# Replace the token-by-token state scan with a chunked, warm-started scan run after attention, with a convergence check and a repair loop

A Trainium2 kernel in Tile, reviewed for correctness before it was run.

## The reference

~~~python
import numpy as np
import jax
import jax.numpy as jnp
def _softmax(x, axis=-1):
    return jax.nn.softmax(x, axis=axis)
def _gelu(x):
    return jax.nn.gelu(x, approximate=True)
def _silu(x):
    return jax.nn.silu(x)
def _sigmoid(x):
    return jax.nn.sigmoid(x)
def _layernorm(x, axis=-1, eps=1e-05):
    m = jnp.mean(x, axis=axis, keepdims=True)
    v = jnp.var(x, axis=axis, keepdims=True)
    return (x - m) / jnp.sqrt(v + eps)
def _scatter_add(tgt, idx, src, axis=0):
    return tgt.at[idx].add(src)
def _segment_sum(src, seg, n):
    return jax.ops.segment_sum(src, seg, n)
kernel_name = 'mk_xattn_seq_d1_seqx_r2_996935'
def setup_inputs(seed: int=0):
    np.random.seed(seed)
    _w = jnp.asarray
    def _rec_inputs():
        import jax
        import jax.numpy as jnp
        _rk = jax.random.key(seed)
        x = 7.22e-05 + 1 * jax.random.normal(jax.random.fold_in(_rk, 1), (1, 4096, 512), jnp.float32)
        _lenS = 4096 - jax.random.randint(jax.random.fold_in(_rk, 7), (1,), 0, max(1, 4096 // 4) + 1, jnp.int32)
        _lenS2 = 3202 - jax.random.randint(jax.random.fold_in(_rk, 8), (1,), 0, max(1, 3202 // 4) + 1, jnp.int32)
        _ctx_1024P = jax.random.normal(jax.random.fold_in(_rk, 11), (1, 16, 512), jnp.float32)
        _ctx_1024c = jax.random.dirichlet(jax.random.fold_in(_rk, 511), 0.3 * jnp.ones((16,), jnp.float32), (1, 3202))
        _ctx_1024t = jnp.einsum('bsk,bkd->bsd', _ctx_1024c, _ctx_1024P)
        _ctx_1024t = _ctx_1024t * jax.lax.rsqrt(jnp.mean(jnp.square(_ctx_1024t)) + 1e-12) * 0.953939
        ctx_1024 = 4.13588e-05 + 0.999923 * (_ctx_1024t + 0.3 * jax.random.normal(jax.random.fold_in(_rk, 611), (1, 3202, 512), jnp.float32))
        itok_BxS2_4_31999 = jax.random.randint(jax.random.fold_in(_rk, 12), (1, 3202), 4, 16000, jnp.int32)
        _ctxb_2048x64P = jax.random.normal(jax.random.fold_in(_rk, 13), (1, 16, 64), jnp.float32)
        _ctxb_2048x64c = jax.random.dirichlet(jax.random.fold_in(_rk, 513), 0.3 * jnp.ones((16,), jnp.float32), (1, 3202))
        _ctxb_2048x64t = jnp.einsum('bsk,bkd->bsd', _ctxb_2048x64c, _ctxb_2048x64P)
        _ctxb_2048x64t = _ctxb_2048x64t * jax.lax.rsqrt(jnp.mean(jnp.square(_ctxb_2048x64t)) + 1e-12) * 0.953939
        ctxb_2048x64 = 0.50053 + 0.288505 * (_ctxb_2048x64t + 0.3 * jax.random.normal(jax.random.fold_in(_rk, 613), (1, 3202, 64), jnp.float32))
        return (x, ctx_1024, itok_BxS2_4_31999, ctxb_2048x64)
    x, ctx_1024, itok_BxS2_4_31999, ctxb_2048x64 = _rec_inputs()
    def _L0_xattn_setup():
        import jax, jax.numpy as jnp
        import numpy as np
        BATCH, T, H, S, P, NH = (4, 1024, 512, 64, 64, 8)
        HD = H // NH
        def _layernorm(x, g, b):
            mu = jnp.mean(x, axis=-1, keepdims=True)
            var = jnp.mean((x - mu) ** 2, axis=-1, keepdims=True)
            return (x - mu) * jax.lax.rsqrt(var + 1e-05) * g + b
        def _mha(q_in, kv_in, W_qkv, b_qkv, W_o, b_o):
            Wq, Wk, Wv = jnp.split(W_qkv, 3, axis=0)
            bq, bk, bv = jnp.split(b_qkv, 3, axis=0)
            def heads(x, W, b):
                y = x @ W.T + b
                return y.reshape(y.shape[0], y.shape[1], NH, HD).transpose(0, 2, 1, 3)
            q, k, v = (heads(q_in, Wq, bq), heads(kv_in, Wk, bk), heads(kv_in, Wv, bv))
            scores = jnp.einsum('bhqd,bhkd->bhqk', q, k) * (1.0 / np.sqrt(HD))
            attn = jax.nn.softmax(scores, axis=-1)
            out = jnp.einsum('bhqk,bhkd->bhqd', attn, v)
            out = out.transpose(0, 2, 1, 3).reshape(q_in.shape)
            return out @ W_o.T + b_o
        key = jax.random.key(seed)
        ks = jax.random.split(key, 16)
        sH = 1.0 / np.sqrt(H)
        d = {}
        d['builder_state'] = jax.random.normal(ks[0], (BATCH, T, H), jnp.float32)
        d['base_state'] = jax.random.normal(ks[1], (BATCH, T, H), jnp.float32)
        d['input_ids'] = jax.random.randint(ks[2], (BATCH, T), 0, 16000)
        d['program_probs'] = jax.random.uniform(ks[3], (BATCH, T, P), jnp.float32)
        d['A'] = jax.random.normal(ks[4], (S, S), jnp.float32) * (0.5 / np.sqrt(S))
        d['Bmat'] = jax.random.normal(ks[5], (H, S), jnp.float32) * sH
        d['Cmat'] = jax.random.normal(ks[6], (S, H), jnp.float32) * (1.0 / np.sqrt(S))
        d['W_in'] = jax.random.normal(ks[7], (H, H), jnp.float32) * sH
        d['b_in'] = jnp.zeros((H,), jnp.float32)
        d['W_qkv'] = jax.random.normal(ks[8], (3 * H, H), jnp.float32) * sH
        d['b_qkv'] = jnp.zeros((3 * H,), jnp.float32)
        d['W_o'] = jax.random.normal(ks[9], (H, H), jnp.float32) * sH
        d['b_o'] = jnp.zeros((H,), jnp.float32)
        d['W_prog'] = jax.random.normal(ks[10], (H, P), jnp.float32) * (1.0 / np.sqrt(P))
        d['b_prog'] = jnp.zeros((H,), jnp.float32)
        d['g1'] = jnp.ones((H,), jnp.float32)
        d['beta1'] = jnp.zeros((H,), jnp.float32)
        d['g2'] = jnp.ones((H,), jnp.float32)
        d['beta2'] = jnp.zeros((H,), jnp.float32)
        return d
    _L0_xattn_all = _L0_xattn_setup()
    _L0_xattn_in = {k: v for k, v in _L0_xattn_all.items() if k in ('A', 'Bmat', 'Cmat', 'W_in', 'b_in', 'W_qkv', 'b_qkv', 'W_o', 'b_o', 'W_prog', 'b_prog', 'g1', 'beta1', 'g2', 'beta2')}
    del _L0_xattn_all
    return {'x': x, 'ctx_1024': ctx_1024, 'itok_BxS2_4_31999': itok_BxS2_4_31999, 'ctxb_2048x64': ctxb_2048x64, 'L0_xattn_A': _L0_xattn_in['A'], 'L0_xattn_Bmat': _L0_xattn_in['Bmat'], 'L0_xattn_Cmat': _L0_xattn_in['Cmat'], 'L0_xattn_W_in': _L0_xattn_in['W_in'], 'L0_xattn_b_in': _L0_xattn_in['b_in'], 'L0_xattn_W_qkv': _L0_xattn_in['W_qkv'], 'L0_xattn_b_qkv': _L0_xattn_in['b_qkv'], 'L0_xattn_W_o': _L0_xattn_in['W_o'], 'L0_xattn_b_o': _L0_xattn_in['b_o'], 'L0_xattn_W_prog': _L0_xattn_in['W_prog'], 'L0_xattn_b_prog': _L0_xattn_in['b_prog'], 'L0_xattn_g1': _L0_xattn_in['g1'], 'L0_xattn_beta1': _L0_xattn_in['beta1'], 'L0_xattn_g2': _L0_xattn_in['g2'], 'L0_xattn_beta2': _L0_xattn_in['beta2']}
def reference(x, ctx_1024, itok_BxS2_4_31999, ctxb_2048x64, L0_xattn_A, L0_xattn_Bmat, L0_xattn_Cmat, L0_xattn_W_in, L0_xattn_b_in, L0_xattn_W_qkv, L0_xattn_b_qkv, L0_xattn_W_o, L0_xattn_b_o, L0_xattn_W_prog, L0_xattn_b_prog, L0_xattn_g1, L0_xattn_beta1, L0_xattn_g2, L0_xattn_beta2):
    import jax
    import jax.numpy as jnp
    def _L0_xattn_ref(builder_state, base_state, input_ids, program_probs, A, Bmat, Cmat, W_in, b_in, W_qkv, b_qkv, W_o, b_o, W_prog, b_prog, g1, beta1, g2, beta2):
        import jax, jax.numpy as jnp
        import numpy as np
        BATCH, T, H, S, P, NH = (4, 1024, 512, 64, 64, 8)
        HD = H // NH
        def _layernorm(x, g, b):
            mu = jnp.mean(x, axis=-1, keepdims=True)
            var = jnp.mean((x - mu) ** 2, axis=-1, keepdims=True)
            return (x - mu) * jax.lax.rsqrt(var + 1e-05) * g + b
        def _mha(q_in, kv_in, W_qkv, b_qkv, W_o, b_o):
            Wq, Wk, Wv = jnp.split(W_qkv, 3, axis=0)
            bq, bk, bv = jnp.split(b_qkv, 3, axis=0)
            def heads(x, W, b):
                y = x @ W.T + b
                return y.reshape(y.shape[0], y.shape[1], NH, HD).transpose(0, 2, 1, 3)
            q, k, v = (heads(q_in, Wq, bq), heads(kv_in, Wk, bk), heads(kv_in, Wv, bv))
            scores = jnp.einsum('bhqd,bhkd->bhqk', q, k) * (1.0 / np.sqrt(HD))
            attn = jax.nn.softmax(scores, axis=-1)
            out = jnp.einsum('bhqk,bhkd->bhqd', attn, v)
            out = out.transpose(0, 2, 1, 3).reshape(q_in.shape)
            return out @ W_o.T + b_o
        residual = builder_state
        x = _layernorm(builder_state, g1, beta1)
        base_n = _layernorm(base_state, g1, beta1)
        x = residual + _mha(x, base_n, W_qkv, b_qkv, W_o, b_o)
        residual = x
        xn = _layernorm(x, g2, beta2)
        U = (xn @ W_in.T + b_in) @ Bmat
        def step(s, u_t):
            s = jax.nn.silu(s @ A.T) + u_t
            return (s, s)
        _, states = jax.lax.scan(step, jnp.zeros((builder_state.shape[0], S), U.dtype), U.transpose(1, 0, 2))
        ssm_out = jnp.einsum('tbs,sh->bth', states, Cmat)
        x = residual + ssm_out
        mod = program_probs.mean(axis=1) @ W_prog.T + b_prog
        return x + mod[:, None, :]
    x = _L0_xattn_ref(x, ctx_1024, itok_BxS2_4_31999, ctxb_2048x64, L0_xattn_A, L0_xattn_Bmat, L0_xattn_Cmat, L0_xattn_W_in, L0_xattn_b_in, L0_xattn_W_qkv, L0_xattn_b_qkv, L0_xattn_W_o, L0_xattn_b_o, L0_xattn_W_prog, L0_xattn_b_prog, L0_xattn_g1, L0_xattn_beta1, L0_xattn_g2, L0_xattn_beta2)
    return x
_drawn_inputs = setup_inputs
def setup_inputs(seed=0):
    import zlib
    import numpy as np
    out = dict(_drawn_inputs(seed))
    spreads = {'L0_xattn_b_in': (0.0, 0.1),
     'L0_xattn_b_qkv': (0.0, 0.1),
     'L0_xattn_b_o': (0.0, 0.1),
     'L0_xattn_b_prog': (0.0, 0.1),
     'L0_xattn_g1': (1.0, 0.2),
     'L0_xattn_beta1': (0.0, 0.1),
     'L0_xattn_g2': (1.0, 0.2),
     'L0_xattn_beta2': (0.0, 0.1)}
    factors = {}
    for name, (base, spread) in spreads.items():
        noise = np.random.default_rng([zlib.crc32(name.encode()), seed]).standard_normal(out[name].shape)
        drawn = base * np.exp(spread * noise) if base else spread * noise
        out[name] = jnp.asarray(drawn.astype(out[name].dtype))
    for name, factor in factors.items():
        out[name] = (out[name] * factor).astype(out[name].dtype)
    return out
~~~

## The kernel before

This version passed the check below.

~~~python
from contextlib import ExitStack
import concourse.bass as bass
import concourse.tile as tile
from concourse import mybir
from concourse.masks import make_identity
from concourse._compat import with_exitstack
F32 = mybir.dt.float32
AF = mybir.ActivationFunctionType
ALU = mybir.AluOpType
AX = mybir.AxisListType
PSUM = bass.MemoryType.PSUM
T, S2, H, NH, HD, NS = 4096, 3202, 512, 8, 64, 64
P = 128
NC = H // P
CK = 124
NCH = -(-S2 // CK)
GC = 4
QK = 458
NQK = -(-S2 // QK)
EK = 2 * GC * CK
NE = -(-S2 // EK)
EPS = 1e-5
def keys(c):
    return min(CK, S2 - c * CK)
@with_exitstack
def xattn_ssm_kernel(
    ctx: ExitStack,
    tc: tile.TileContext,
    x: bass.AP,
    ctx_in: bass.AP,
    ctxb: bass.AP,
    at: bass.AP,
    bmat: bass.AP,
    cmat: bass.AP,
    w_in: bass.AP,
    b_in: bass.AP,
    wqkv_t: bass.AP,
    b_qkv: bass.AP,
    wo_t: bass.AP,
    b_o: bass.AP,
    wprog_t: bass.AP,
    b_prog: bass.AP,
    g1: bass.AP,
    beta1: bass.AP,
    g2: bass.AP,
    beta2: bass.AP,
    out: bass.AP,
):
    nc = tc.nc
    const = ctx.enter_context(tc.tile_pool(name="const", bufs=1))
    ln = ctx.enter_context(tc.tile_pool(name="ln", bufs=2))
    ps_s = ctx.enter_context(tc.tile_pool(name="ps_s", bufs=3, space=PSUM))
    ps_t = ctx.enter_context(tc.tile_pool(name="ps_t", bufs=2, space=PSUM))
    ps_o = ctx.enter_context(tc.tile_pool(name="ps_o", bufs=1, space=PSUM))
    ps_m = ctx.enter_context(tc.tile_pool(name="ps_m", bufs=1, space=PSUM))
    ps_z = ctx.enter_context(tc.tile_pool(name="ps_z", bufs=1, space=PSUM))
    ident = const.tile([P, P], F32, name="ident")
    make_identity(nc, ident)
    ones = const.tile([P, 1], F32, name="ones")
    nc.vector.memset(ones, 1.0)
    neg_half = const.tile([P, 1], F32, name="neg_half")
    nc.gpsimd.memset(neg_half, -0.5)
    g1s = const.tile([P, NC], F32, name="g1s")
    be1s = const.tile([P, NC], F32, name="be1s")
    g2s = const.tile([P, NC], F32, name="g2s")
    be2s = const.tile([P, NC], F32, name="be2s")
    bqkv = const.tile([P, 3 * NC], F32, name="bqkv")
    for t, src in ((g1s, g1), (be1s, beta1), (g2s, g2), (be2s, beta2), (bqkv, b_qkv)):
        nc.sync.dma_start(t, src)
    kt = const.tile([P, NC, S2], F32, name="kt")
    v = const.tile([CK, NCH, H], F32, name="v")
    def normalize(xt, n, name):
        st = ln.tile([P, nc.vector.BN_STATS_DIM], F32, tag="st", name=f"st_{name}")
        nc.vector.bn_stats(st[:n], xt[:n])
        mv = ln.tile([P, nc.vector.BN_AGGR_DIM], F32, tag="mv", name=f"mv_{name}")
        nc.vector.bn_aggr(mv[:n], st[:n])
        ve = ln.tile([P, 1], F32, tag="ve", name=f"ve_{name}")
        nc.gpsimd.tensor_scalar(ve[:n], mv[:n, 1:2], EPS, None, ALU.add)
        rstd = ln.tile([P, 1], F32, tag="rstd", name=f"rstd_{name}")
        nc.gpsimd.tensor_tensor(rstd[:n], ve[:n], neg_half[:n], ALU.pow)
        xh = ln.tile([P, H], F32, tag="xh", name=f"xh_{name}")
        nc.vector.tensor_scalar(
            xh[:n], xt[:n], mv[:n, 0:1], rstd[:n], ALU.subtract, ALU.mult
        )
        return xh
    def affine_t(dst, xh, n, g, be, name):
        tp = ps_t.tile([P, NC, P], F32, tag="pt", name=f"tp_{name}")
        for c in range(NC):
            nc.tensor.transpose(
                tp[:, c, :n], xh[:n, c * P : (c + 1) * P], ident[:n, :n]
            )
        for c in range(NC):
            nc.vector.tensor_scalar(
                dst[:, c, :n],
                tp[:, c, :n],
                g[:, c : c + 1],
                be[:, c : c + 1],
                ALU.mult,
                ALU.add,
            )
    with tc.tile_pool(name="wkv", bufs=1) as wp, tc.tile_pool(
        name="cin", bufs=3
    ) as cin, tc.tile_pool(name="cT", bufs=2) as ctp:
        wk = wp.tile([P, NC, H], F32, name="wk")
        wv = wp.tile([P, NC, H], F32, name="wv")
        wsrc = wqkv_t.rearrange("(c p) o -> p c o", p=P)
        nc.scalar.dma_start(wk, wsrc[:, :, H : 2 * H])
        nc.scalar.dma_start(wv, wsrc[:, :, 2 * H : 3 * H])
        for g in range(0, NCH, GC):
            chunks = range(g, min(g + GC, NCH))
            k0 = g * CK
            n_g = sum(keys(c) for c in chunks)
            ct = ctp.tile([P, NC, GC * CK], F32, tag="ct", name=f"ct_{g}")
            for c in chunks:
                n, o = keys(c), (c - g) * CK
                xt = cin.tile([CK, H], F32, tag="cx", name=f"cx_{c}")
                nc.sync.dma_start(xt[:n], ctx_in[c * CK : c * CK + n, :])
                xh = normalize(xt, n, f"c{c}")
                affine_t(ct[:, :, o : o + n], xh, n, g1s, be1s, f"c{c}")
                pv = ps_s.tile([P, 512], F32, tag="s", name=f"pv_{c}")
                for i in range(NC):
                    nc.tensor.matmul(
                        pv[:n, :H],
                        ct[:, i, o : o + n],
                        wv[:, i, :],
                        start=(i == 0),
                        stop=(i == NC - 1),
                    )
                nc.scalar.copy(v[:n, c, :], pv[:n, :H])
            for hp in range(NC):
                pk = ps_s.tile([P, 512], F32, tag="s", name=f"pk_{g}_{hp}")
                for i in range(NC):
                    nc.tensor.matmul(
                        pk[:, :n_g],
                        wk[:, i, hp * P : (hp + 1) * P],
                        ct[:, i, :n_g],
                        start=(i == 0),
                        stop=(i == NC - 1),
                    )
                nc.scalar.activation(
                    kt[:, hp, k0 : k0 + n_g],
                    pk[:, :n_g],
                    AF.Identity,
                    bias=bqkv[:, NC + hp : NC + hp + 1],
                )
    wq = const.tile([P, NC, H], F32, name="wq")
    wo = const.tile([P, NC, H], F32, name="wo")
    nc.scalar.dma_start(wq, wqkv_t[:, 0:H].rearrange("(c p) o -> p c o", p=P))
    nc.scalar.dma_start(wo, wo_t.rearrange("(c p) o -> p c o", p=P))
    bo = const.tile([P, H], F32, name="bo")
    nc.scalar.dma_start(bo, b_o.partition_broadcast(P))
    a_t = const.tile([NS, NS], F32, name="a_t")
    nc.scalar.dma_start(a_t, at)
    a_half = const.tile([NS, NS], F32, name="a_half")
    nc.vector.tensor_scalar(a_half, a_t, 0.5, None, ALU.mult)
    c_aug = const.tile([NS + 1, H], F32, name="c_aug")
    nc.scalar.dma_start(c_aug[:NS], cmat)
    wc = const.tile([P, NC, NS], F32, name="wc")
    bu = const.tile([NS, 1], F32, name="bu")
    with tc.tile_pool(name="prep", bufs=1) as pp:
        win = pp.tile([P, NC, H], F32, name="win")
        nc.scalar.dma_start(win, w_in.rearrange("(c p) i -> p c i", p=P))
        bm = pp.tile([P, NC, NS], F32, name="bm")
        nc.scalar.dma_start(bm, bmat.rearrange("(c p) s -> p c s", p=P))
        bi = pp.tile([P, NC], F32, name="bi")
        nc.scalar.dma_start(bi, b_in)
        for i in range(NC):
            pw = ps_m.tile([P, 512], F32, tag="m", name=f"pw_{i}")
            for c in range(NC):
                nc.tensor.matmul(
                    pw[:, :NS],
                    win[:, c, i * P : (i + 1) * P],
                    bm[:, c, :],
                    start=(c == 0),
                    stop=(c == NC - 1),
                )
            nc.vector.tensor_copy(wc[:, i, :], pw[:, :NS])
        pb = ps_m.tile([P, 512], F32, tag="m", name="pb")
        for c in range(NC):
            nc.tensor.matmul(
                pb[:NS, 0:1],
                bm[:, c, :],
                bi[:, c : c + 1],
                start=(c == 0),
                stop=(c == NC - 1),
            )
        nc.vector.tensor_copy(bu, pb[:NS, 0:1])
        nf = S2 // CK
        cb = pp.tile([CK, NCH, NS], F32, name="cb")
        nc.scalar.dma_start(
            cb[:, :nf, :], ctxb[: nf * CK, :].rearrange("(c p) d -> p c d", p=CK)
        )
        nc.scalar.dma_start(cb[: keys(nf), nf, :], ctxb[nf * CK :, :])
        wp_t = pp.tile([NS, H], F32, name="wp_t")
        nc.scalar.dma_start(wp_t, wprog_t)
        bp = pp.tile([1, H], F32, name="bp")
        nc.scalar.dma_start(bp, b_prog)
        pm = ps_m.tile([P, 512], F32, tag="m", name="pm")
        for c in range(NCH):
            n = keys(c)
            nc.tensor.matmul(
                pm[:NS, 0:1],
                cb[:n, c, :],
                ones[:n],
                start=(c == 0),
                stop=(c == NCH - 1),
            )
        mean = pp.tile([NS, 1], F32, name="mean")
        nc.vector.tensor_scalar(mean, pm[:NS, 0:1], 1.0 / S2, None, ALU.mult)
        pr = ps_m.tile([P, 512], F32, tag="m", name="pr")
        nc.tensor.matmul(pr[0:1, :], mean, wp_t, start=True, stop=True)
        nc.vector.tensor_tensor(c_aug[NS : NS + 1, :], pr[0:1, :], bp, ALU.add)
    xp = ctx.enter_context(tc.tile_pool(name="xp", bufs=2))
    wk1 = ctx.enter_context(tc.tile_pool(name="wk1", bufs=1))
    pp_ = ctx.enter_context(tc.tile_pool(name="pp", bufs=2))
    ptp = ctx.enter_context(tc.tile_pool(name="ptp", bufs=3))
    x1p = ctx.enter_context(tc.tile_pool(name="x1p", bufs=4))
    scan = ctx.enter_context(tc.tile_pool(name="scan", bufs=2))
    small = ctx.enter_context(tc.tile_pool(name="small", bufs=2))
    def attention(b, done):
        xt = xp.tile([P, H], F32, tag="x", name=f"x_{b}")
        nc.sync.dma_start(xt, x[b * P : (b + 1) * P, :])
        xh = normalize(xt, P, f"x{b}")
        xn = xp.tile([P, NC, P], F32, tag="xn", name=f"xn_{b}")
        affine_t(xn, xh, P, g1s, be1s, f"x{b}")
        qt = xp.tile([P, NC, P], F32, tag="qt", name=f"qt_{b}")
        pq = ps_m.tile([P, 512], F32, tag="m", name=f"pq_{b}")
        for hp in range(NC):
            for i in range(NC):
                nc.tensor.matmul(
                    pq[:, hp * P : (hp + 1) * P],
                    wq[:, i, hp * P : (hp + 1) * P],
                    xn[:, i, :],
                    start=(i == 0),
                    stop=(i == NC - 1),
                )
        for hp in range(NC):
            nc.vector.tensor_scalar(
                qt[:, hp, :],
                pq[:, hp * P : (hp + 1) * P],
                bqkv[:, hp : hp + 1],
                HD**-0.5,
                ALU.add,
                ALU.mult,
            )
        x1 = x1p.tile([P, H], F32, tag="x1", name=f"x1_{b}")
        nc.gpsimd.tensor_tensor(x1, xt, bo, ALU.add)
        den = small.tile([P, NH, NE], F32, tag="den", name=f"den_{b}")
        po = ps_o.tile([P, H], F32, tag="o", name=f"po_{b}")
        yield
        for h in range(NH):
            r0, hp = (h % 2) * HD, h // 2
            p = pp_.tile([P, S2], F32, tag="p", name=f"p_{b}_{h}")
            mx = small.tile([P, NQK], F32, tag="mx", name=f"mx_{b}_{h}")
            for j in range(NQK):
                k0 = j * QK
                n = min(QK, S2 - k0)
                s = ps_s.tile([P, 512], F32, tag="s", name=f"s_{b}_{h}_{j}")
                nc.tensor.matmul(
                    s[:, :n],
                    qt[r0 : r0 + HD, hp, :],
                    kt[r0 : r0 + HD, hp, k0 : k0 + n],
                    start=True,
                    stop=True,
                )
                nc.vector.tensor_scalar(
                    p[:, k0 : k0 + n],
                    s[:, :n],
                    1.0,
                    None,
                    ALU.mult,
                    ALU.max,
                    accum_out=mx[:, j : j + 1],
                )
                yield
            nm = small.tile([P, 1], F32, tag="nm", name=f"nm_{b}_{h}")
            nc.vector.tensor_reduce(nm, mx, AX.X, ALU.max, negate=True)
            for j in range(NE):
                part = p[:, j * EK : min(S2, (j + 1) * EK)]
                nc.scalar.activation(
                    part, part, AF.Exp, bias=nm, accum_out=den[:, h, j : j + 1]
                )
            for g in range(0, NCH, GC):
                chunks = range(g, min(g + GC, NCH))
                pt_ps = ps_t.tile([P, NC, P], F32, tag="pt", name=f"pp_{b}_{h}_{g}")
                for c in chunks:
                    nc.tensor.transpose(
                        pt_ps[: keys(c), c - g, :],
                        p[:, c * CK : c * CK + keys(c)],
                        ident,
                    )
                pt = ptp.tile([CK, GC, P], F32, tag="pt", name=f"pt_{b}_{h}_{g}")
                copy = nc.scalar.copy if (g // GC) % 2 else nc.vector.tensor_copy
                if keys(chunks[-1]) == CK:
                    copy(pt, pt_ps[:CK])
                else:
                    for c in chunks:
                        copy(pt[: keys(c), c - g, :], pt_ps[: keys(c), c - g, :])
                for c in chunks:
                    n = keys(c)
                    nc.tensor.matmul(
                        po[:, h * HD : (h + 1) * HD],
                        pt[:n, c - g, :],
                        v[:n, c, h * HD : (h + 1) * HD],
                        start=(c == 0),
                        stop=(c == NCH - 1),
                    )
                yield
        rden = small.tile([P, NH], F32, tag="rden", name=f"rden_{b}")
        nc.vector.tensor_reduce(rden, den, AX.X, ALU.add)
        nc.vector.reciprocal(rden, rden)
        o = wk1.tile([P, H], F32, tag="o", name=f"o_{b}")
        nc.vector.tensor_tensor(
            o.rearrange("p (h d) -> p h d", h=NH),
            po.rearrange("p (h d) -> p h d", h=NH),
            rden.unsqueeze(2).to_broadcast([P, NH, HD]),
            ALU.mult,
        )
        ot_ps = ps_t.tile([P, NC, P], F32, tag="pt", name=f"ot_{b}")
        ot = wk1.tile([P, NC, P], F32, tag="ot", name=f"ots_{b}")
        for c in range(NC):
            nc.tensor.transpose(ot_ps[:, c, :], o[:, c * P : (c + 1) * P], ident)
        for c in range(NC):
            nc.vector.tensor_scalar(
                ot[:, c, :],
                ot_ps[:, c, :],
                bqkv[:, 2 * NC + c : 2 * NC + c + 1],
                None,
                ALU.add,
            )
        pa = ps_m.tile([P, 512], F32, tag="m", name=f"pa_{b}")
        for c in range(NC):
            nc.tensor.matmul(
                pa, ot[:, c, :], wo[:, c, :], start=(c == 0), stop=(c == NC - 1)
            )
        nc.vector.tensor_tensor(x1, pa, x1, ALU.add)
        xh2 = normalize(x1, P, f"y{b}")
        xn2 = wk1.tile([P, NC, P], F32, tag="xn2", name=f"xn2_{b}")
        affine_t(xn2, xh2, P, g2s, be2s, f"y{b}")
        pu = ps_m.tile([P, 512], F32, tag="m", name=f"pu_{b}")
        for c in range(NC):
            nc.tensor.matmul(
                pu[:NS, :P], wc[:, c, :], xn2[:, c, :], start=(c == 0), stop=(c == NC - 1)
            )
        u = scan.tile([NS, P + 1], F32, tag="u", name=f"u_{b}")
        nc.vector.tensor_scalar(u[:, 1:], pu[:NS, :P], bu, None, ALU.add)
        done.extend((x1, u))
    def states(b, x1, u, before, done):
        h = scan.tile([NS, P + 1], F32, tag="h", name=f"h_{b}")
        if before is None:
            nc.vector.memset(u[:, 0:1], 0.0)
            nc.vector.memset(h[:, 0:1], 0.0)
        else:
            nc.gpsimd.tensor_copy(u[:, 0:1], before[0][:, P : P + 1])
            nc.gpsimd.tensor_copy(h[:, 0:1], before[1][:, P : P + 1])
        z = ps_z.tile([NS, P], F32, tag="z", name=f"z_{b}")
        nc.tensor.matmul(z, a_t, u[:, 0:P], start=True, stop=True)
        for t in range(P):
            nc.tensor.matmul(
                z[:, t : t + 1],
                a_half,
                h[:, t : t + 1],
                start=False,
                stop=True,
                skip_group_check=True,
            )
            th = scan.tile([NS, 1], F32, tag="th", name=f"th_{b}_{t}")
            nc.scalar.activation(th, z[:, t : t + 1], AF.Tanh, scale=0.5)
            nc.vector.scalar_tensor_tensor(
                h[:, t + 1 : t + 2], th, 1.0, z[:, t : t + 1], ALU.add, ALU.mult
            )
            yield
        s = scan.tile([NS + 1, P], F32, tag="s", name=f"st_{b}")
        nc.vector.memset(s[NS : NS + 1, :], 1.0)
        nc.vector.scalar_tensor_tensor(s[:NS], h[:, 1:], 0.5, u[:, 1:], ALU.mult, ALU.add)
        py = ps_m.tile([P, 512], F32, tag="m", name=f"py_{b}")
        nc.tensor.matmul(py, s, c_aug, start=True, stop=True)
        y = xp.tile([P, H], F32, tag="y", name=f"y_{b}")
        nc.vector.tensor_tensor(y, py, x1, ALU.add)
        nc.sync.dma_start(out[b * P : (b + 1) * P, :], y)
        done.extend((u, h))
    before, ready = None, None
    for b in range(T // P + 1):
        att, now, parts = [], [], []
        if ready is not None:
            parts.append(states(b - 1, *ready, before, now))
        if b < T // P:
            parts.append(attention(b, att))
        while parts:
            parts = [g for g in parts if next(g, g) is not g]
        before, ready = now or None, att or None
def _columns(a):
    return a.reshape(-1, P).T
_L = "L0_xattn_"
_INS = [
    ("x", lambda a: a[0]),
    ("ctx_1024", lambda a: a[0]),
    ("ctxb_2048x64", lambda a: a[0]),
    (_L + "A", lambda a: a.T),
    (_L + "Bmat", None),
    (_L + "Cmat", None),
    (_L + "W_in", None),
    (_L + "b_in", _columns),
    (_L + "W_qkv", lambda a: a.T),
    (_L + "b_qkv", _columns),
    (_L + "W_o", lambda a: a.T),
    (_L + "b_o", None),
    (_L + "W_prog", lambda a: a.T),
    (_L + "b_prog", lambda a: a.reshape(1, -1)),
    (_L + "g1", _columns),
    (_L + "beta1", _columns),
    (_L + "g2", _columns),
    (_L + "beta2", _columns),
]
def kernel(**inputs):
    import numpy as _np
    import concourse.bacc as _bacc
    import concourse.tile as _tile
    from concourse import mybir as _mybir
    from concourse.bass_utils import run_bass_kernel_spmd as _run
    nc = _bacc.Bacc("TRN2", target_bir_lowering=False, num_devices=1)
    arrays, args = {}, []
    for name, lay in _INS:
        a = _np.asarray(inputs[name])
        a = _np.ascontiguousarray(lay(a) if lay else a)
        arrays[f"in_{name}_dram"] = a
        args.append(
            nc.dram_tensor(
                f"in_{name}_dram", a.shape, _mybir.dt.from_np(a.dtype), kind="ExternalInput"
            ).ap()
        )
    args.append(nc.dram_tensor("out_dram", (T, H), F32, kind="ExternalOutput").ap())
    with _tile.TileContext(nc) as tc:
        xattn_ssm_kernel(tc, *args)
    r = _run(nc, [arrays], core_ids=[0])
    return r.results[0]["out_dram"].reshape(1, T, H)
~~~

## The change

The serial recurrence of 4096 steps is replaced by 256 chunks of 16 tokens, advanced together as 128 columns on each of two 64-partition halves through a block-diagonal A. Attention now runs first for all blocks, leaving the scan input in a resident `u` tile and the residual plus modulation in a DRAM tile `x1d`. Three sweeps (a warm-up over the last 8 positions, then two full ones) carry end states from chunk to chunk, and the third emits the output. A tolerance test on the chunk-end states triggers a repair loop only when the sweeps have not converged.

~~~diff
--- before.py
+++ after.py
@@ -4,12 +4,14 @@
 from concourse import mybir
 from concourse.masks import make_identity
 from concourse._compat import with_exitstack
 F32 = mybir.dt.float32
+I32 = mybir.dt.int32
 AF = mybir.ActivationFunctionType
 ALU = mybir.AluOpType
 AX = mybir.AxisListType
 PSUM = bass.MemoryType.PSUM
+DRAM = bass.MemoryType.DRAM
 T, S2, H, NH, HD, NS = 4096, 3202, 512, 8, 64, 64
 P = 128
 NC = H // P
 CK = 124
@@ -19,8 +21,12 @@
 NQK = -(-S2 // QK)
 EK = 2 * GC * CK
 NE = -(-S2 // EK)
 EPS = 1e-5
+L = 16
+WARM = 8
+NCK = T // L // 2
+TOL = 2.0**-21
 def keys(c):
     return min(CK, S2 - c * CK)
 @with_exitstack
 def xattn_ssm_kernel(
@@ -48,13 +54,16 @@
 ):
     nc = tc.nc
     const = ctx.enter_context(tc.tile_pool(name="const", bufs=1))
     ln = ctx.enter_context(tc.tile_pool(name="ln", bufs=2))
-    ps_s = ctx.enter_context(tc.tile_pool(name="ps_s", bufs=3, space=PSUM))
-    ps_t = ctx.enter_context(tc.tile_pool(name="ps_t", bufs=2, space=PSUM))
-    ps_o = ctx.enter_context(tc.tile_pool(name="ps_o", bufs=1, space=PSUM))
-    ps_m = ctx.enter_context(tc.tile_pool(name="ps_m", bufs=1, space=PSUM))
-    ps_z = ctx.enter_context(tc.tile_pool(name="ps_z", bufs=1, space=PSUM))
+    dram = ctx.enter_context(tc.tile_pool(name="dram", bufs=1, space=DRAM))
+    x1d = dram.tile([T, H], F32, name="x1d")
+    u = const.tile([P, L, NCK], F32, name="u")
+    actx = ctx.enter_context(ExitStack())
+    ps_s = actx.enter_context(tc.tile_pool(name="ps_s", bufs=3, space=PSUM))
+    ps_t = actx.enter_context(tc.tile_pool(name="ps_t", bufs=2, space=PSUM))
+    ps_o = actx.enter_context(tc.tile_pool(name="ps_o", bufs=1, space=PSUM))
+    ps_m = actx.enter_context(tc.tile_pool(name="ps_m", bufs=2, space=PSUM))
     ident = const.tile([P, P], F32, name="ident")
     make_identity(nc, ident)
     ones = const.tile([P, 1], F32, name="ones")
     nc.vector.memset(ones, 1.0)
@@ -148,16 +157,21 @@
     nc.scalar.dma_start(wq, wqkv_t[:, 0:H].rearrange("(c p) o -> p c o", p=P))
     nc.scalar.dma_start(wo, wo_t.rearrange("(c p) o -> p c o", p=P))
     bo = const.tile([P, H], F32, name="bo")
     nc.scalar.dma_start(bo, b_o.partition_broadcast(P))
-    a_t = const.tile([NS, NS], F32, name="a_t")
-    nc.scalar.dma_start(a_t, at)
-    a_half = const.tile([NS, NS], F32, name="a_half")
+    modb = const.tile([P, H], F32, name="modb")
+    a_t = const.tile([P, P], F32, name="a_t")
+    nc.vector.memset(a_t, 0.0)
+    c2 = const.tile([P, H], F32, name="c2")
+    for k in (0, NS):
+        nc.scalar.dma_start(a_t[k : k + NS, k : k + NS], at)
+        nc.scalar.dma_start(c2[k : k + NS], cmat)
+    a_half = const.tile([P, P], F32, name="a_half")
     nc.vector.tensor_scalar(a_half, a_t, 0.5, None, ALU.mult)
-    c_aug = const.tile([NS + 1, H], F32, name="c_aug")
-    nc.scalar.dma_start(c_aug[:NS], cmat)
+    c_half = const.tile([P, H], F32, name="c_half")
+    nc.vector.tensor_scalar(c_half, c2, 0.5, None, ALU.mult)
     wc = const.tile([P, NC, NS], F32, name="wc")
-    bu = const.tile([NS, 1], F32, name="bu")
+    bu = const.tile([P, 1], F32, name="bu")
     with tc.tile_pool(name="prep", bufs=1) as pp:
         win = pp.tile([P, NC, H], F32, name="win")
         nc.scalar.dma_start(win, w_in.rearrange("(c p) i -> p c i", p=P))
         bm = pp.tile([P, NC, NS], F32, name="bm")
@@ -183,9 +197,10 @@
                 bi[:, c : c + 1],
                 start=(c == 0),
                 stop=(c == NC - 1),
             )
-        nc.vector.tensor_copy(bu, pb[:NS, 0:1])
+        for k in (0, NS):
+            nc.vector.tensor_copy(bu[k : k + NS], pb[:NS, 0:1])
         nf = S2 // CK
         cb = pp.tile([CK, NCH, NS], F32, name="cb")
         nc.scalar.dma_start(
             cb[:, :nf, :], ctxb[: nf * CK, :].rearrange("(c p) d -> p c d", p=CK)
@@ -208,17 +223,23 @@
         mean = pp.tile([NS, 1], F32, name="mean")
         nc.vector.tensor_scalar(mean, pm[:NS, 0:1], 1.0 / S2, None, ALU.mult)
         pr = ps_m.tile([P, 512], F32, tag="m", name="pr")
         nc.tensor.matmul(pr[0:1, :], mean, wp_t, start=True, stop=True)
-        nc.vector.tensor_tensor(c_aug[NS : NS + 1, :], pr[0:1, :], bp, ALU.add)
-    xp = ctx.enter_context(tc.tile_pool(name="xp", bufs=2))
-    wk1 = ctx.enter_context(tc.tile_pool(name="wk1", bufs=1))
-    pp_ = ctx.enter_context(tc.tile_pool(name="pp", bufs=2))
-    ptp = ctx.enter_context(tc.tile_pool(name="ptp", bufs=3))
-    x1p = ctx.enter_context(tc.tile_pool(name="x1p", bufs=4))
-    scan = ctx.enter_context(tc.tile_pool(name="scan", bufs=2))
-    small = ctx.enter_context(tc.tile_pool(name="small", bufs=2))
-    def attention(b, done):
+        mod = pp.tile([1, H], F32, name="mod")
+        nc.vector.tensor_tensor(mod, pr[0:1, :], bp, ALU.add)
+        ones_row = pp.tile([1, P], F32, name="ones_row")
+        nc.vector.memset(ones_row, 1.0)
+        pmod = ps_m.tile([P, 512], F32, tag="m", name="pmod")
+        nc.tensor.matmul(pmod, ones_row, mod, start=True, stop=True)
+        nc.vector.tensor_copy(modb, pmod)
+    xp = actx.enter_context(tc.tile_pool(name="xp", bufs=2))
+    wk1 = actx.enter_context(tc.tile_pool(name="wk1", bufs=1))
+    pp_ = actx.enter_context(tc.tile_pool(name="pp", bufs=2))
+    ptp = actx.enter_context(tc.tile_pool(name="ptp", bufs=3))
+    x1p = actx.enter_context(tc.tile_pool(name="x1p", bufs=4))
+    scan = actx.enter_context(tc.tile_pool(name="scan", bufs=2))
+    small = actx.enter_context(tc.tile_pool(name="small", bufs=2))
+    def attention(b):
         xt = xp.tile([P, H], F32, tag="x", name=f"x_{b}")
         nc.sync.dma_start(xt, x[b * P : (b + 1) * P, :])
         xh = normalize(xt, P, f"x{b}")
         xn = xp.tile([P, NC, P], F32, tag="xn", name=f"xn_{b}")
@@ -246,9 +267,8 @@
         x1 = x1p.tile([P, H], F32, tag="x1", name=f"x1_{b}")
         nc.gpsimd.tensor_tensor(x1, xt, bo, ALU.add)
         den = small.tile([P, NH, NE], F32, tag="den", name=f"den_{b}")
         po = ps_o.tile([P, H], F32, tag="o", name=f"po_{b}")
-        yield
         for h in range(NH):
             r0, hp = (h % 2) * HD, h // 2
             p = pp_.tile([P, S2], F32, tag="p", name=f"p_{b}_{h}")
             mx = small.tile([P, NQK], F32, tag="mx", name=f"mx_{b}_{h}")
@@ -271,9 +291,8 @@
                     ALU.mult,
                     ALU.max,
                     accum_out=mx[:, j : j + 1],
                 )
-                yield
             nm = small.tile([P, 1], F32, tag="nm", name=f"nm_{b}_{h}")
             nc.vector.tensor_reduce(nm, mx, AX.X, ALU.max, negate=True)
             for j in range(NE):
                 part = p[:, j * EK : min(S2, (j + 1) * EK)]
@@ -304,9 +323,8 @@
                         v[:n, c, h * HD : (h + 1) * HD],
                         start=(c == 0),
                         stop=(c == NCH - 1),
                     )
-                yield
         rden = small.tile([P, NH], F32, tag="rden", name=f"rden_{b}")
         nc.vector.tensor_reduce(rden, den, AX.X, ALU.add)
         nc.vector.reciprocal(rden, rden)
         o = wk1.tile([P, H], F32, tag="o", name=f"o_{b}")
@@ -341,55 +359,113 @@
         for c in range(NC):
             nc.tensor.matmul(
                 pu[:NS, :P], wc[:, c, :], xn2[:, c, :], start=(c == 0), stop=(c == NC - 1)
             )
-        u = scan.tile([NS, P + 1], F32, tag="u", name=f"u_{b}")
-        nc.vector.tensor_scalar(u[:, 1:], pu[:NS, :P], bu, None, ALU.add)
-        done.extend((x1, u))
-    def states(b, x1, u, before, done):
-        h = scan.tile([NS, P + 1], F32, tag="h", name=f"h_{b}")
-        if before is None:
-            nc.vector.memset(u[:, 0:1], 0.0)
-            nc.vector.memset(h[:, 0:1], 0.0)
-        else:
-            nc.gpsimd.tensor_copy(u[:, 0:1], before[0][:, P : P + 1])
-            nc.gpsimd.tensor_copy(h[:, 0:1], before[1][:, P : P + 1])
-        z = ps_z.tile([NS, P], F32, tag="z", name=f"z_{b}")
-        nc.tensor.matmul(z, a_t, u[:, 0:P], start=True, stop=True)
-        for t in range(P):
-            nc.tensor.matmul(
-                z[:, t : t + 1],
-                a_half,
-                h[:, t : t + 1],
-                start=False,
-                stop=True,
-                skip_group_check=True,
-            )
-            th = scan.tile([NS, 1], F32, tag="th", name=f"th_{b}_{t}")
-            nc.scalar.activation(th, z[:, t : t + 1], AF.Tanh, scale=0.5)
-            nc.vector.scalar_tensor_tensor(
-                h[:, t + 1 : t + 2], th, 1.0, z[:, t : t + 1], ALU.add, ALU.mult
-            )
-            yield
-        s = scan.tile([NS + 1, P], F32, tag="s", name=f"st_{b}")
-        nc.vector.memset(s[NS : NS + 1, :], 1.0)
-        nc.vector.scalar_tensor_tensor(s[:NS], h[:, 1:], 0.5, u[:, 1:], ALU.mult, ALU.add)
-        py = ps_m.tile([P, 512], F32, tag="m", name=f"py_{b}")
-        nc.tensor.matmul(py, s, c_aug, start=True, stop=True)
-        y = xp.tile([P, H], F32, tag="y", name=f"y_{b}")
-        nc.vector.tensor_tensor(y, py, x1, ALU.add)
-        nc.sync.dma_start(out[b * P : (b + 1) * P, :], y)
-        done.extend((u, h))
-    before, ready = None, None
-    for b in range(T // P + 1):
-        att, now, parts = [], [], []
-        if ready is not None:
-            parts.append(states(b - 1, *ready, before, now))
-        if b < T // P:
-            parts.append(attention(b, att))
-        while parts:
-            parts = [g for g in parts if next(g, g) is not g]
-        before, ready = now or None, att or None
+        half, c0 = divmod(b * P // L, NCK)
+        nc.vector.tensor_scalar(
+            u[half * NS : (half + 1) * NS, :, c0 : c0 + P // L].rearrange(
+                "s j c -> s c j"
+            ),
+            pu[half * NS : (half + 1) * NS, :P].rearrange("s (c j) -> s c j", j=L),
+            bu[half * NS : (half + 1) * NS],
+            None,
+            ALU.add,
+        )
+        x1m = x1p.tile([P, H], F32, tag="x1m", name=f"x1m_{b}")
+        nc.gpsimd.tensor_tensor(x1m, x1, modb, ALU.add)
+        nc.sync.dma_start(x1d[b * P : (b + 1) * P, :], x1m)
+    for b in range(T // P):
+        attention(b)
+    actx.close()
+    sp = ctx.enter_context(tc.tile_pool(name="sp", bufs=1))
+    thp = ctx.enter_context(tc.tile_pool(name="thp", bufs=2))
+    yp = ctx.enter_context(tc.tile_pool(name="yp", bufs=3))
+    ps_z = ctx.enter_context(tc.tile_pool(name="ps_z", bufs=5, space=PSUM))
+    ps_y = ctx.enter_context(tc.tile_pool(name="ps_y", bufs=3, space=PSUM))
+    us = sp.tile([P, NCK], F32, name="us")
+    nc.vector.memset(us[:, 0:1], 0.0)
+    nc.vector.tensor_copy(us[:, 1:], u[:, L - 1, : NCK - 1])
+    nc.vector.tensor_copy(us[NS:, 0:1], u[:NS, L - 1, NCK - 1 :])
+    he = [sp.tile([P, NCK], F32, name=f"he{i}") for i in range(2)]
+    h = sp.tile([P, L, NCK], F32, name="h")
+    ok = sp.tile([P, NCK], F32, name="ok")
+    def move(dst, t):
+        nc.vector.tensor_copy(dst[:, 1:], t[:, : NCK - 1])
+        nc.vector.tensor_copy(dst[NS:, 0:1], t[:NS, NCK - 1 :])
+    def sweep(first, start, name, each=None):
+        banks = {}
+        for j in range(first, L):
+            q = j // 4
+            if q not in banks:
+                z = ps_z.tile([P, 4, NCK], F32, tag="z", name=f"z_{name}_{q}")
+                if q:
+                    nc.tensor.matmul(
+                        z, a_t, u[:, 4 * q - 1 : 4 * q + 3, :], start=True, stop=True
+                    )
+                else:
+                    nc.tensor.matmul(z[:, 0, :], a_t, us, start=True, stop=False)
+                    nc.tensor.matmul(
+                        z[:, 1:, :], a_t, u[:, :3, :], start=False, stop=True,
+                        skip_group_check=True,
+                    )
+                banks[q] = z
+            zj = banks[q][:, j % 4, :]
+            before = h[:, j - 1, :] if j > first else start
+            if before is not None:
+                nc.tensor.matmul(
+                    zj, a_half, before, start=False, stop=True, skip_group_check=True
+                )
+            th = thp.tile([P, NCK], F32, tag="th", name=f"th_{name}_{j}")
+            nc.scalar.activation(th, zj, AF.Tanh, scale=0.5)
+            nc.vector.scalar_tensor_tensor(h[:, j, :], th, 1.0, zj, ALU.add, ALU.mult)
+            if each is not None:
+                each(j)
+    x1r = x1d.rearrange("(v c j) o -> v j c o", v=2, j=L)
+    outr = out.rearrange("(v c j) o -> v j c o", v=2, j=L)
+    def output(j, name):
+        for v in range(2):
+            s = slice(v * NS, (v + 1) * NS)
+            xr = yp.tile([P, H], F32, tag=f"xr{v}", name=f"xr_{name}_{j}_{v}")
+            nc.sync.dma_start(xr, x1r[v, j])
+            py = ps_y.tile([P, H], F32, tag="y", name=f"py_{name}_{j}_{v}")
+            nc.tensor.matmul(py, h[s, j, :], c_half[s], start=True, stop=False)
+            nc.tensor.matmul(py, u[s, j, :], c2[s], start=False, stop=True)
+            y = yp.tile([P, H], F32, tag=f"y{v}", name=f"y_{name}_{j}_{v}")
+            nc.vector.tensor_tensor(y, py, xr, ALU.add)
+            nc.scalar.dma_start(outr[v, j], y)
+    for t in he:
+        nc.vector.memset(t[:, 0:1], 0.0)
+    sweep(L - WARM, None, "a")
+    move(he[0], h[:, L - 1, :])
+    sweep(0, he[0], "b")
+    move(he[1], h[:, L - 1, :])
+    sweep(0, he[1], "c", each=lambda j: output(j, "c"))
+    top = sp.tile([P, 1], F32, name="top")
+    nc.vector.tensor_reduce(
+        top, h[:, L - 1, :], AX.X, ALU.max, apply_absolute_value=True
+    )
+    nc.vector.tensor_scalar(top, top, TOL, None, ALU.mult)
+    df = sp.tile([P, NCK], F32, name="df")
+    move(he[0], h[:, L - 1, :])
+    nc.vector.tensor_tensor(df, he[0], he[1], ALU.subtract)
+    nc.vector.tensor_scalar(ok, df, top, None, ALU.is_le)
+    nc.vector.tensor_scalar(df, df, -1.0, None, ALU.mult)
+    nc.vector.tensor_scalar(df, df, top, None, ALU.is_le)
+    nc.vector.tensor_tensor(ok, ok, df, ALU.mult)
+    bad = sp.tile([P, 1], F32, name="bad")
+    nc.vector.tensor_reduce(bad, ok, AX.X, ALU.add, negate=True)
+    nc.vector.tensor_scalar(bad, bad, float(NCK), None, ALU.add)
+    pbad = ps_y.tile([P, H], F32, tag="y", name="pbad")
+    nc.tensor.matmul(pbad[0:1, 0:1], bad, ones, start=True, stop=True)
+    nbad = sp.tile([1, 1], I32, name="nbad")
+    nc.vector.tensor_copy(nbad, pbad[0:1, 0:1])
+    n = nc.values_load(nbad[0:1, 0:1], min_val=0, max_val=P * NCK)
+    with tc.If(n > 0):
+        with tc.For_i(0, 2 * NCK, 1):
+            sweep(0, he[0], "r")
+            move(he[0], h[:, L - 1, :])
+        for j in range(L):
+            output(j, "r")
 def _columns(a):
     return a.reshape(-1, P).T
 _L = "L0_xattn_"
 _INS = [
~~~

## The check

The check is the build for the chip, then a run in the instruction-level simulator with its race detector on. The run must end, and the outputs must be finite and agree with the reference within bounds. The ways it can end:

A. it passes
B. a data race: two accesses to the same memory (SBUF, PSUM or DRAM) that nothing orders, a PSUM bank conflict among them
C. a semaphore race: a wait that different increments can meet, or an increment or clear that is not ordered with a wait and can change what the wait sees
D. deadlock or hang: instructions wait on each other for ever, whether the build finds the cycle, the simulator stops, or the run times out
E. NaN or inf turns up in an output or on the way
F. wrong values: finite, but they differ from the reference by more than the check allows
G. a read of memory that was never written or still holds another tile's data, or an access out of bounds
H. the build refuses the kernel: no space, an operand or instruction that the hardware rules do not allow, or a check of the builder such as low-precision accumulation
I. the chip stops the program with an error

## The review, before the run

**Least trusted: the hand-over from `pu` to `u`.** The projection still writes `pu[:NS, :P], wc[:, c, :], xn2[:, c, :]`. `wc` is `[P, NC, NS]`, so each of the four matmuls has 64 output rows and fills partitions 0–63 only.

The new reader takes `pu[half * NS : (half + 1) * NS, :P]`, with `half, c0 = divmod(b * P // L, NCK)`. With P=128, L=16 and NCK=128 this is `divmod(8*b, 128)`.
- For b = 0..15, half is 0 and the read matches the write.
- For b = 16, `divmod(128, 128)` gives half = 1 and c0 = 0, so VectorE reads partitions 64–127 of `pu_16`. No matmul into that tile has written them.

No other instruction fills those rows. An output of 64 rows covers two whole quadrants, so nothing spills upward. The two "m" slots rotate through `pq`, `pa` and `pu`. `pq` and `pa` both write all 128 partitions by 512 columns, so the upper half of the slot holds an earlier tile's bytes. The simulator refuses such a read. On silicon it would pass as stale attention values and spoil the second half of the sequence.

The destination `u[64:128]` and the bias `bu[64:128]` are correct: `bu` is copied to both halves by `for k in (0, NS)`. Only the matmul's output rows disagree with the reader. Sixteen blocks run cleanly before this one.

**Ordering of that read.** It follows the matmuls into the same tile, and the slot's earlier users are waited for at the first write. This makes it an unwritten read, not a race.

**PSUM space.** Attention uses 3+2+1+2 = 8 banks. After `actx.close()` the scan uses 5+3 = 8. A sweep needs at most four `z` banks out of five, so no slot cycle appears.

**SBUF space.** With slots padded to 32 bytes, const is about 140.1 kB, `ln` 4.4 kB and the attention pools 67.1 kB. That is about 211.5 kB against about 212,800 bytes. It fits with little margin.

**Layout of `u`.** The destination is viewed as `s c j` with 8 chunks by 16 positions, and the source as `s (c j)`. The shapes agree, and the 32 blocks cover both halves exactly once.

**Accumulation in `sweep`.**
- For q > 0, one start matmul covers all 512 columns.
- For q = 0, `z[:, 0, :]` starts and clears the bank's bits, so the start=False matmul into `z[:, 1:, :]` overwrites.
- Later `a_half` matmuls add where the bits are set.
- The block-diagonal `a_t` is zeroed before its two DMAs, so the halves do not mix.

**Recurrence.** `h` holds (tanh(z/2)+1)·z, twice the silu, and `a_half` and `c_half` absorb the factor. `us` and `move` shift by one chunk and carry the last column of the lower half into column 0 of the upper half. Column 0 of the lower half stays zero.

**Warm sweep.** It writes `h` for j = 8..15, and after it only `h[:, L-1, :]` is read before sweep "b" rewrites all 16 positions.

**DRAM tile.** `x1d` is written in 32 row blocks and read through `(v c j) o -> v j c o`. It is a pool tile, so the dependency is tracked. The writes of `out` by "c" and "r" are tracked as well.

**Modulation.** `mod` is broadcast by a one-row matmul into `modb` and added once, in `x1m`.

**Convergence and repair.** The two-sided comparison counts failures up to 16384, exact in fp32. If repair runs, 256 sweeps cover the chain of 256 chunks. The dynamic `If` and `For_i` carry some build risk, but nothing in them is plainly illegal.

Chances: A 2%, B 2%, C 1%, D 2%, E 2%, F 4%, G 80%, H 6%, I 1%.

Forecast: G.

## The result

The version read memory that it had not written, or went out of bounds.

~~~text
RuntimeError: Attempt to read data for psum tensor pu_16_16783 (id: 2111) accessed memory that's potentially conflicting with
  - pq_16_15893 (line 248, id: 1994)
~~~

## The repair

A later version passed the same check. Against the failing version:

~~~diff
--- before.py
+++ after.py
@@ -355,12 +355,16 @@
         xh2 = normalize(x1, P, f"y{b}")
         xn2 = wk1.tile([P, NC, P], F32, tag="xn2", name=f"xn2_{b}")
         affine_t(xn2, xh2, P, g2s, be2s, f"y{b}")
+        half, c0 = divmod(b * P // L, NCK)
         pu = ps_m.tile([P, 512], F32, tag="m", name=f"pu_{b}")
         for c in range(NC):
             nc.tensor.matmul(
-                pu[:NS, :P], wc[:, c, :], xn2[:, c, :], start=(c == 0), stop=(c == NC - 1)
-            )
-        half, c0 = divmod(b * P // L, NCK)
+                pu[half * NS : (half + 1) * NS, :P],
+                wc[:, c, :],
+                xn2[:, c, :],
+                start=(c == 0),
+                stop=(c == NC - 1),
+            )
         nc.vector.tensor_scalar(
             u[half * NS : (half + 1) * NS, :, c0 : c0 + P // L].rearrange(
                 "s j c -> s c j"
@@ -402,7 +406,7 @@
                         z, a_t, u[:, 4 * q - 1 : 4 * q + 3, :], start=True, stop=True
                     )
                 else:
-                    nc.tensor.matmul(z[:, 0, :], a_t, us, start=True, stop=False)
+                    nc.tensor.matmul(z[:, 0, :], a_t, us, start=True, stop=True)
                     nc.tensor.matmul(
                         z[:, 1:, :], a_t, u[:, :3, :], start=False, stop=True,
                         skip_group_check=True,
~~~

## Which parts matter

Each of these was run through the same check:

- only the part of the repair at lines 358 to 358 (from `pu = ps_m.tile([P, 512], F32, tag="m", name=f"pu_{b}")`) of the failing version: read memory that it had not written, or went out of bounds, as before
- only the part of the repair at lines 405 to 405 (from `nc.tensor.matmul(z[:, 0, :], a_t, us, start=True, stop=False)`) of the failing version: read memory that it had not written, or went out of bounds, as before
- the repair without its part at lines 361 to 363 (from `pu[:NS, :P], wc[:, c, :], xn2[:, c, :], start=(c == 0), stop=(c == NC `) of the failing version: read memory that it had not written, or went out of bounds, as before

## Why

**The fault.** Writer and reader of `pu` name different partitions. The matmul kept its old output, `pu[:NS, :P], wc[:, c, :], xn2[:, c, :]`. `wc` is `[P, NC, NS]`, so each matmul produces 64 output rows, and they land on partitions 0–63.

The changed reader takes `pu[half * NS : (half + 1) * NS, :P]`, with `half, c0 = divmod(b * P // L, NCK)`. With P=128, L=16 and NCK=128 this is `divmod(8*b, 128)`. For b = 0 to 15 `half` is 0 and the slices agree. At b = 16 it is `divmod(128, 128)`, so `half` is 1 and VectorE reads partitions 64–127, which no matmul into `pu_16` wrote.

**How the message arises.** Tag "m" of `ps_m` has two slots. Eight "m" tiles come before attention: four `pw`, `pb`, `pm`, `pr` and `pmod`. Each block then takes `pq`, `pa` and `pu` in that order, so counting from 0 `pq_16` is tile 56 and `pu_16` is tile 58. If the two slots alternate, these two share one and `pa_16` has the other.

`pq_16` filled all 128 partitions and 512 columns. `pu_16` overwrote only partitions 0–63, columns 0–127. The rows read at 64–127 therefore still belonged to `pq_16`, the tile that the tool names as the conflict for reading `pu_16_16783`.

**What the repair does.** The decisive part is the matmul's new output, `pu[half * NS : (half + 1) * NS, :P],`. For the second half of the blocks the projection now lands on partitions 64–127. The reader, the bias `bu[64:128]` and the destination `u[64:128]` already used those partitions. This cures the fault: the intended values are now where the reader looks.

Moving `half, c0 = divmod(b * P // L, NCK)` above the matmul changes no data. It only defines `half` before its new use.

**What the runs of parts show.**
- The early assignment alone, with the old one still in place, fails as before.
- The `stop=True` edit alone fails as before.
- The repair without the matmul part fails as before, so that part is necessary.

By the code, the matmul edit needs the early assignment, and the two together should cure this fault. That pair without the `stop` edit was not run.

**Not settled.** The change of `nc.tensor.matmul(z[:, 0, :], a_t, us, start=True, stop=False)` to `stop=True` has nothing to do with this message. It lies in `sweep`, which the code issues only after all the attention blocks. Whether the simulator or builder would have objected to that group later is not shown: the full repair passed with the edit, and no run has the matmul part without it. Slot alternation is an assumption, and the count rests on it; the tool confirms the pairing for block 16 only.

## On a chip

It would do harm, silently: VectorE would read what an earlier tile left in the reused PSUM slot, for block 16 the query projection, and `u` would be wrong from token 2048 (16 × 128) onward. This rests on the code and on the page "PSUM — Partial Sum Buffer" of the Trainium skill, by which bytes that a matmul does not write keep their old data; no chip run is shown.

## The review in hindsight

The review was right in cause, place and letter. The deciding step was to evaluate `divmod(8*b, 128)` at the block where `half` changes, and to set the 64 rows that `wc` yields against the partitions the reader takes. It also noted that `bu` and `u` were right in the upper half, which left the matmul's output as the one mismatch.

It said that the slot "holds an earlier tile's bytes" and that `pq` and `pa` both fill a whole slot, but not which tile it was. Counting the "m" tiles, with the slots taken in turn, would have named `pq_16`, the tile in the tool's message.

Its account of `sweep` for q = 0 followed the start flags and the written-bits. It did not discuss the `stop=False` on `z[:, 0, :]`, which the repair also changes. No run shows whether that line was a second fault, so this is an open point and not a proven miss.

## What to carry to other kernels

When a change makes the consumer of a PSUM tile read a partition range that depends on a loop index, check that the producer's output slice uses the same range, and evaluate both at the first trip where the index moves to the other range. A plain matmul fills as many partitions as its stationary operand has columns, starting where the output slice starts. In a rotating tag the unwritten rows can hold an earlier tile's data, and the trips before the index moves can all run cleanly before the first bad read.
